# Loop bounds of the pipelined chunk loop and the semaphore waits at the start of each chunk in the scalar and tensor engine programs

A Trainium2 kernel in raw Bass, reviewed for correctness before it was run.

## The reference

~~~python
import numpy as np
import jax
import jax.numpy as jnp
def _softmax(x, axis=-1):
    return jax.nn.softmax(x, axis=axis)
def _gelu(x):
    return jax.nn.gelu(x, approximate=True)
def _silu(x):
    return jax.nn.silu(x)
def _sigmoid(x):
    return jax.nn.sigmoid(x)
def _layernorm(x, axis=-1, eps=1e-05):
    m = jnp.mean(x, axis=axis, keepdims=True)
    v = jnp.var(x, axis=axis, keepdims=True)
    return (x - m) / jnp.sqrt(v + eps)
def _scatter_add(tgt, idx, src, axis=0):
    return tgt.at[idx].add(src)
def _segment_sum(src, seg, n):
    return jax.ops.segment_sum(src, seg, n)
kernel_name = 'mk_adaln_ffn_d1_seqx_r4_86e2f0'
def setup_inputs(seed: int=0):
    np.random.seed(seed)
    _w = jnp.asarray
    def _rec_inputs():
        import jax
        import jax.numpy as jnp
        _rk = jax.random.key(seed)
        x = -7.109e-05 + 0.9999 * jax.random.normal(jax.random.fold_in(_rk, 1), (8, 256, 1024), jnp.float32)
        _lenS = 256 - jax.random.randint(jax.random.fold_in(_rk, 7), (8,), 0, max(1, 256 // 4) + 1, jnp.int32)
        _lenS2 = 256 - jax.random.randint(jax.random.fold_in(_rk, 8), (8,), 0, max(1, 256 // 4) + 1, jnp.int32)
        itok_B_0_15 = jax.random.randint(jax.random.fold_in(_rk, 11), (8,), 0, 16, jnp.int32)
        return (x, itok_B_0_15)
    x, itok_B_0_15 = _rec_inputs()
    def _L0_cond_setup():
        import jax, jax.numpy as jnp
        import numpy as np
        MAX_LORAS = 16
        IN, OUT = (1024, 1024)
        B, S = (8, 512)
        key = jax.random.key(seed)
        k1, k2, k3 = jax.random.split(key, 3)
        x = jax.random.normal(k1, (B, S, IN), dtype=jnp.float32)
        adapter_ids = jax.random.randint(k2, (B,), 0, MAX_LORAS)
        weight = jax.random.normal(k3, (MAX_LORAS, OUT, IN), dtype=jnp.float32) * 0.02
        return {'x': x, 'adapter_ids': adapter_ids, 'weight': weight}
    _L0_cond_all = _L0_cond_setup()
    _L0_cond_in = {k: v for k, v in _L0_cond_all.items() if k in ('weight',)}
    del _L0_cond_all
    def _L0_ffn_setup():
        import jax, jax.numpy as jnp
        import numpy as np
        B, L, H, Dh, M = (4, 512, 16, 64, 256)
        D = H * Dh
        key = jax.random.key(seed)
        kx, ku, kd, kp = jax.random.split(key, 4)
        x = jax.random.normal(kx, (B, L, D), dtype=jnp.float32)
        up = jax.random.normal(ku, (H, Dh, M), dtype=jnp.float32)
        down = jax.random.normal(kd, (H, M, Dh), dtype=jnp.float32)
        perm = jax.random.permutation(kp, D)
        return {'x': x, 'up': up, 'down': down, 'perm': perm}
    _L0_ffn_all = _L0_ffn_setup()
    _L0_ffn_in = {k: v for k, v in _L0_ffn_all.items() if k in ('up', 'down', 'perm')}
    del _L0_ffn_all
    return {'x': x, 'itok_B_0_15': itok_B_0_15, 'L0_cond_weight': _L0_cond_in['weight'], 'L0_ffn_up': _L0_ffn_in['up'], 'L0_ffn_down': _L0_ffn_in['down'], 'L0_ffn_perm': _L0_ffn_in['perm']}
def reference(x, itok_B_0_15, L0_cond_weight, L0_ffn_up, L0_ffn_down, L0_ffn_perm):
    import jax
    import jax.numpy as jnp
    def _L0_cond_ref(x, adapter_ids, weight):
        import jax, jax.numpy as jnp
        import numpy as np
        MAX_LORAS = 16
        IN, OUT = (1024, 1024)
        B, S = (8, 512)
        w = weight[adapter_ids]
        return jnp.einsum('bsi,boi->bso', x, w)
    def _L0_ffn_ref(x, up, down, perm):
        import jax, jax.numpy as jnp
        import numpy as np
        B, L, H, Dh, M = (4, 512, 16, 64, 256)
        D = H * Dh
        b, l, Dm = x.shape
        h, d = (up.shape[0], up.shape[1])
        unperm = jnp.argsort(perm)
        t = x.reshape(b * l, Dm)
        t = t[:, perm]
        t = t.reshape(b * l, h, d)
        t = jnp.einsum('bhd,hdm->bhm', t, up)
        t = jax.nn.gelu(t, approximate=False)
        t = jnp.einsum('bhm,hmd->bhd', t, down)
        t = t.reshape(b * l, h * d)
        t = t[:, unperm]
        out = t.reshape(b, l, Dm)
        return out
    x = x + _L0_ffn_ref(_L0_cond_ref(x, itok_B_0_15, L0_cond_weight), L0_ffn_up, L0_ffn_down, L0_ffn_perm)
    return x
_drawn_inputs = setup_inputs
def setup_inputs(seed=0):
    import zlib
    import numpy as np
    out = dict(_drawn_inputs(seed))
    spreads = {}
    factors = {}
    for name, (base, spread) in spreads.items():
        noise = np.random.default_rng([zlib.crc32(name.encode()), seed]).standard_normal(out[name].shape)
        drawn = base * np.exp(spread * noise) if base else spread * noise
        out[name] = jnp.asarray(drawn.astype(out[name].dtype))
    for name, factor in factors.items():
        out[name] = (out[name] * factor).astype(out[name].dtype)
    return out
~~~

## The kernel before

This version passed the check below.

~~~python
from contextlib import ExitStack
import numpy as np
import concourse.bass as bass
from concourse import mybir
F32 = mybir.dt.float32
F32R = mybir.dt.float32r
I32 = mybir.dt.int32
ALU = mybir.AluOpType
ACT = mybir.ActivationFunctionType
P = 128
B, S, D = 8, 256, 1024
NW = 16
H, DH, M = 16, 64, 256
KT = D // P
OU = 256
OT = OU // P
LPB = D // OU
BC = 2
CH = B // BC
TOK = BC * S
LU = BC * LPB
FU = H // 2
MT = M // P
HALF = KT // 2
WRAW, WS, XS = 4, 2, 2
TG, SS, HS, XR, YS = 4, 2, 2, 8, 2
LAG = 3
PROLOGUE = [("L", i) for i in range(LU)]
BODY = [("L", 0)]
for _i in range(1, LU):
    BODY += [("L", _i), ("F", _i - 1)]
BODY += [("F", FU - 1)]
EPILOGUE = [("F", i) for i in range(FU)]
def build(nc, x_cols, x_rows, w, up, down, perm, ids, out_rows):
    y_rows = nc.dram_tensor("y_rows", [CH * D, TOK], F32, kind="Internal").ap()
    ctx = ExitStack()
    with ctx:
        def sb(name, shape, dt):
            return ctx.enter_context(nc.sbuf_tensor(name, shape, dt))
        def pb(name, shape):
            return ctx.enter_context(nc.psum_tensor(name, shape, F32))
        def sem(name):
            return ctx.enter_context(nc.semaphore(name))
        ids_sb = sb("ids_sb", [1, B], I32)
        idx = sb("idx", [P, CH, FU], I32)
        w_raw = sb("w_raw", [P, WRAW, KT, OU], F32)
        w_hi = sb("w_hi", [P, WS, KT, OU], F32R)
        w_lo = sb("w_lo", [P, WS, KT, OU], F32R)
        x_raw = sb("x_raw", [P, KT, S], F32)
        x_hi = sb("x_hi", [P, XS, KT, S], F32R)
        x_lo = sb("x_lo", [P, XS, KT, S], F32R)
        up_hi = sb("up_hi", [P, H, M], F32R)
        up_lo = sb("up_lo", [P, H, M], F32R)
        down_sb = sb("down_sb", [P, H, MT, DH], F32)
        y_out = sb("y_out", [P, YS, OT, S], F32)
        t_raw = sb("t_raw", [P, TG, TOK], F32)
        t_split = sb("t_split", [P, SS, 2, TOK], F32R)
        hidden = sb("hidden", [P, HS, 2, MT, TOK], F32)
        rows = sb("rows", [P, XR, TOK], F32)
        up_raw = hidden[:, :, :, :, :].rearrange("p s h m t -> p (s h m t)").rearrange("p (h m) -> p h m", h=H)
        ps_y = [pb(f"ps_y{i}", [P, OT, S]) for i in range(2)]
        ps_up = [pb(f"ps_up{i}", [P, MT, TOK]) for i in range(2)]
        ps_dn = [pb(f"ps_dn{i}", [P, TOK]) for i in range(2)]
        ids_in = sem("ids_in")
        perm_in = sem("perm_in")
        w_in = [sem(f"w_in{i}") for i in range(WRAW)]
        x_in = sem("x_in")
        up_in = sem("up_in")
        down_in = sem("down_in")
        y_parked = [sem(f"y_parked{i}") for i in range(YS)]
        t_in = [sem(f"t_in{i}") for i in range(TG)]
        rows_in = [sem(f"rows_in{i}") for i in range(XR)]
        out_written = [sem(f"out_written{i}") for i in range(XR)]
        idx_ready = sem("idx_ready")
        w_hi_done = sem("w_hi_done")
        w_lo_done = sem("w_lo_done")
        x_hi_done = sem("x_hi_done")
        x_lo_done = sem("x_lo_done")
        up_hi_done = sem("up_hi_done")
        up_lo_done = sem("up_lo_done")
        lora_done = sem("lora_done")
        y_copied = sem("y_copied")
        t_hi_done = sem("t_hi_done")
        t_lo_done = sem("t_lo_done")
        up_done = sem("up_done")
        gelu_done = sem("gelu_done")
        down_done = sem("down_done")
        added = sem("added")
        block = ctx.enter_context(nc.Block())
        def over_chunks(eng, steps):
            steps(0, None, True)
            with eng.Fori(0, CH - 2) as c:
                steps(c + 1, c, True)
            steps(CH - 1, CH - 2, False)
            steps(None, CH - 1, False)
        def plan(lora, ffn):
            return BODY if lora is not None and ffn is not None else PROLOGUE if ffn is None else EPILOGUE
        @block.sync
        def _(sp):
            sp.dma_start(ids_sb[:, :], ids).then_inc(ids_in, 16)
            sp.dma_start(idx[:, 0, :], perm).then_inc(perm_in, 16)
            sp.wait_ge(ids_in, 16)
            def loads(chunk):
                for r in range(BC):
                    b = BC * chunk + r
                    if not isinstance(b, int) or b > 0:
                        sp.wait_ge(x_lo_done, b)
                    sp.dma_start(x_raw[:, :, :], x_cols[bass.ds(b, 1), :, :, :].rearrange("a p k s -> (a p) k s")).then_inc(x_in, 16)
                    adapter = sp.value_load(ids_sb[0:1, bass.ds(b, 1)], min_val=0, max_val=NW - 1)
                    for q in range(LPB):
                        i = LPB * r + q
                        g = LU * chunk + i
                        if not isinstance(g, int) or g >= WRAW:
                            sp.wait_ge(w_lo_done, 2 * (g - WRAW + 1))
                        sp.dma_start(w_raw[:, i % WRAW, :, :],
                                     w[bass.ds(adapter * LPB + q, 1), :, :, :].rearrange("a p k o -> (a p) k o")).then_inc(w_in[i % WRAW], 16)
            loads(0)
            for part in range(2):
                sp.dma_start(up_raw[part * DH:(part + 1) * DH, :, :], up).then_inc(up_in, 16)
            sp.dma_start(down_sb[:, :, :, :], down).then_inc(down_in, 16)
            with sp.Fori(1, CH) as chunk:
                loads(chunk)
        @block.gpsimd
        def _(pool):
            pool.wait_ge(perm_in, 16)
            for chunk in range(1, CH):
                nc.gpsimd.tensor_scalar(idx[:, chunk, :], idx[:, 0, :], D * chunk, None, ALU.add).then_inc(idx_ready, 1)
            pool.wait_ge(idx_ready, CH - 1)
            for chunk in range(CH):
                def rows_of(i):
                    return bass.IndirectOffsetOnAxis(ap=idx[:, chunk, i:i + 1], axis=0)
                def scatter(i):
                    pool.wait_ge(added, FU * chunk + i + 1)
                    nc.gpsimd.indirect_dma_start(out_rows, rows_of(i), rows[:, i, :], None).then_inc(out_written[i], 16)
                for s in range(YS):
                    pool.wait_ge(y_parked[s], 16 * (LU // YS) * (chunk + 1))
                for i in range(FU):
                    f = FU * chunk + i
                    if f >= TG:
                        pool.wait_ge(t_lo_done, f - TG + 1)
                    nc.gpsimd.indirect_dma_start(t_raw[:, i % TG, :], None, y_rows[0:D * (chunk + 1), :], rows_of(i)).then_inc(t_in[i % TG], 16)
                    if chunk > 0:
                        pool.wait_ge(out_written[i], 16 * chunk)
                    nc.gpsimd.indirect_dma_start(rows[:, i, :], None, x_rows, rows_of(i)).then_inc(rows_in[i], 16)
                    if i >= LAG:
                        scatter(i - LAG)
                for i in range(FU - LAG, FU):
                    scatter(i)
            for s in range(XR):
                pool.wait_ge(out_written[s], 16 * CH)
        @block.scalar
        def _(act):
            def w_high(chunk, i):
                g = LU * chunk + i
                act.wait_ge(w_in[i % WRAW], 16 * ((LU // WRAW) * chunk + i // WRAW + 1))
                if not isinstance(g, int) or g >= WS:
                    act.wait_ge(lora_done, g - WS + 1)
                for n in range(2):
                    k = slice(n * HALF, (n + 1) * HALF)
                    nc.scalar.activation(w_hi[:, i % WS, k, :], w_raw[:, i % WRAW, k, :], ACT.Copy).then_inc(w_hi_done, 1)
            def x_high(b, slot):
                act.wait_ge(x_in, 16 * (b + 1))
                if not isinstance(b, int) or b >= XS:
                    act.wait_ge(lora_done, LPB * (b - XS + 1))
                nc.scalar.activation(x_hi[:, slot, :, :], x_raw[:, :, :], ACT.Copy).then_inc(x_hi_done, 1)
            def y_away(chunk, i):
                g = LU * chunk + i
                row, tok = (i % LPB) * OU, (i // LPB) * S
                act.wait_ge(lora_done, g + 1)
                if not isinstance(g, int) or g >= YS:
                    act.wait_ge(y_parked[i % YS], 16 * ((LU // YS) * chunk + i // YS))
                nc.scalar.activation(y_out[:, i % YS, :, :], ps_y[i % 2][:, :, :], ACT.Copy).then_inc(y_copied, 1)
                act.wait_ge(y_copied, g + 1)
                act.dma_start(y_rows[bass.ds(D * chunk + row, OU), tok:tok + S].rearrange("(o p) s -> p o s", o=OT),
                              y_out[:, i % YS, :, :]).then_inc(y_parked[i % YS], 16)
            def t_high(chunk, i):
                act.wait_ge(t_in[i % TG], 16 * ((FU // TG) * chunk + i // TG + 1))
                act.wait_ge(up_done, 2 * (FU * chunk + max(i - SS + 1, 0)))
                nc.scalar.activation(t_split[0:DH, i % SS, 0, :], t_raw[0:DH, i % TG, :], ACT.Copy).then_inc(t_hi_done, 1)
                nc.scalar.activation(t_split[DH:P, i % SS, 1, :], t_raw[DH:P, i % TG, :], ACT.Copy).then_inc(t_hi_done, 1)
            def gelu(chunk, i):
                act.wait_ge(down_done, FU * chunk + max(i - HS + 1, 0))
                for h in range(2):
                    act.wait_ge(up_done, 2 * (FU * chunk + i) + h + 1)
                    nc.scalar.activation(hidden[:, i % HS, h, :, :], ps_up[h][:, :, :], ACT.Gelu).then_inc(gelu_done, 1)
            x_high(0, 0)
            w_high(0, 0)
            def steps(lora, ffn, more):
                if lora is None:
                    t_high(ffn, 0)
                for kind, i in plan(lora, ffn):
                    if kind == "L":
                        if i + 1 < LU:
                            w_high(lora, i + 1)
                        elif more:
                            w_high(lora + 1, 0)
                        if i == 2:
                            x_high(BC * lora + 1, 1)
                        if i == 2 + LPB and more:
                            x_high(BC * lora + 2, 0)
                        if ffn is not None and i == 1:
                            t_high(ffn, 0)
                        y_away(lora, i)
                        if ffn is None and i in (3, 4):
                            act.wait_ge(up_in, 32)
                            h = slice((i - 3) * H // 2, (i - 2) * H // 2)
                            nc.scalar.activation(up_hi[:, h, :], up_raw[:, h, :], ACT.Copy).then_inc(up_hi_done, 1)
                    else:
                        if i + 1 < FU:
                            t_high(ffn, i + 1)
                        if not isinstance(ffn, int):
                            act.wait_ge(up_lo_done, 2)
                        gelu(ffn, i)
            over_chunks(act, steps)
        @block.vector
        def _(dve):
            def w_low(chunk, i):
                g = LU * chunk + i
                for n in range(2):
                    k = slice(n * HALF, (n + 1) * HALF)
                    dve.wait_ge(w_hi_done, 2 * g + n + 1)
                    nc.vector.tensor_tensor(w_lo[:, i % WS, k, :], w_raw[:, i % WRAW, k, :],
                                            w_hi[:, i % WS, k, :].bitcast(F32), ALU.subtract).then_inc(w_lo_done, 1)
            def x_low(b, slot):
                dve.wait_ge(x_hi_done, b + 1)
                nc.vector.tensor_tensor(x_lo[:, slot, :, :], x_raw[:, :, :], x_hi[:, slot, :, :].bitcast(F32),
                                        ALU.subtract).then_inc(x_lo_done, 1)
            def t_low(chunk, i):
                f = FU * chunk + i
                dve.wait_ge(t_hi_done, 2 * (f + 1))
                nc.vector.tensor_tensor(t_split[DH:P, i % SS, 0, :], t_raw[0:DH, i % TG, :],
                                        t_split[0:DH, i % SS, 0, :].bitcast(F32), ALU.subtract)
                nc.vector.tensor_tensor(t_split[0:DH, i % SS, 1, :], t_raw[DH:P, i % TG, :],
                                        t_split[DH:P, i % SS, 1, :].bitcast(F32), ALU.subtract).then_inc(t_lo_done, 1)
            def add_x(chunk, i):
                f = FU * chunk + i
                dve.wait_ge(rows_in[i], 16 * (chunk + 1))
                dve.wait_ge(down_done, f + 1)
                nc.vector.tensor_tensor(rows[:, i, :], ps_dn[i % 2][:, :], rows[:, i, :], ALU.add).then_inc(added, 1)
            x_low(0, 0)
            w_low(0, 0)
            def steps(lora, ffn, more):
                if lora is None:
                    t_low(ffn, 0)
                for kind, i in plan(lora, ffn):
                    if kind == "L":
                        if i + 1 < LU:
                            w_low(lora, i + 1)
                        elif more:
                            w_low(lora + 1, 0)
                        if i == 2:
                            x_low(BC * lora + 1, 1)
                        if i == 2 + LPB and more:
                            x_low(BC * lora + 2, 0)
                        if ffn is not None and i == 1:
                            t_low(ffn, 0)
                        if ffn is None and i in (3, 4):
                            dve.wait_ge(up_hi_done, i - 2)
                            h = slice((i - 3) * H // 2, (i - 2) * H // 2)
                            nc.vector.tensor_tensor(up_lo[:, h, :], up_raw[:, h, :], up_hi[:, h, :].bitcast(F32),
                                                    ALU.subtract).then_inc(up_lo_done, 1)
                    else:
                        if i + 1 < FU:
                            t_low(ffn, i + 1)
                        if i > 0:
                            add_x(ffn, i - 1)
                if ffn is not None:
                    add_x(ffn, FU - 1)
            over_chunks(dve, steps)
        @block.tensor
        def _(pe):
            def lora_unit(chunk, i):
                g = LU * chunk + i
                xs, ws = i // LPB, i % WS
                if i % LPB == 0:
                    pe.wait_ge(x_lo_done, BC * chunk + xs + 1)
                if not isinstance(g, int) or g >= 2:
                    pe.wait_ge(y_copied, g - 1)
                for o in range(OT):
                    col = slice(o * P, (o + 1) * P)
                    for k in range(KT):
                        if o == 0 and k % HALF == 0:
                            pe.wait_ge(w_lo_done, 2 * g + k // HALF + 1)
                        acc = ps_y[i % 2][:, o, :]
                        nc.tensor.matmul(acc, w_hi[:, ws, k, col], x_hi[:, xs, k, :], start=(k == 0), stop=False)
                        nc.tensor.matmul(acc, w_hi[:, ws, k, col], x_lo[:, xs, k, :], start=False, stop=False)
                        last = nc.tensor.matmul(acc, w_lo[:, ws, k, col], x_hi[:, xs, k, :], start=False, stop=(k == KT - 1))
                last.then_inc(lora_done, 1)
            def up_unit(chunk, i):
                f = FU * chunk + i
                pe.wait_ge(t_lo_done, f + 1)
                for h in range(2):
                    pe.wait_ge(gelu_done, 2 * FU * chunk + max(2 * (i - 1) + h + 1, 0))
                    for m in range(MT):
                        col = slice(m * P, (m + 1) * P)
                        nc.tensor.matmul(ps_up[h][:, m, :], up_hi[:, 2 * i + h, col], t_split[:, i % SS, h, :], start=True, stop=False)
                        last = nc.tensor.matmul(ps_up[h][:, m, :], up_lo[:, 2 * i + h, col], t_split[:, i % SS, h, :], start=False, stop=True)
                    last.then_inc(up_done, 1)
            def down_unit(chunk, i):
                f = FU * chunk + i
                pe.wait_ge(gelu_done, 2 * (f + 1))
                pe.wait_ge(added, FU * chunk + max(i - 1, 0))
                for m in range(MT):
                    for h in range(2):
                        last = nc.tensor.matmul(ps_dn[i % 2][h * DH:(h + 1) * DH, :], down_sb[:, 2 * i + h, m, :],
                                                hidden[:, i % HS, h, m, :], start=(m == 0), stop=(m == MT - 1))
                last.then_inc(down_done, 1)
            def steps(lora, ffn, more):
                for kind, i in plan(lora, ffn):
                    if kind == "L":
                        lora_unit(lora, i)
                    else:
                        up_unit(ffn, i)
                        if i > 0:
                            down_unit(ffn, i - 1)
                if ffn is None:
                    pe.wait_ge(up_lo_done, 2)
                    pe.wait_ge(down_in, 16)
                else:
                    down_unit(ffn, FU - 1)
            over_chunks(pe, steps)
def kernel(x, itok_B_0_15, L0_cond_weight, L0_ffn_up, L0_ffn_down, L0_ffn_perm):
    import concourse.bacc as bacc
    from concourse.bass_utils import run_bass_kernel_spmd
    x, w = np.asarray(x), np.asarray(L0_cond_weight)
    up, down = np.asarray(L0_ffn_up), np.asarray(L0_ffn_down)
    perm, ids = np.asarray(L0_ffn_perm), np.asarray(itok_B_0_15)
    arrays = {
        "x_cols": x.reshape(B, S, KT, P).transpose(0, 3, 2, 1),
        "x_rows": x.reshape(CH, BC, S, D).transpose(0, 3, 1, 2).reshape(CH * D, TOK),
        "w": w.reshape(NW * LPB, OU, KT, P).transpose(0, 3, 2, 1),
        "up": up.transpose(1, 0, 2),
        "down": down.reshape(H, MT, P, DH).transpose(2, 0, 1, 3),
        "perm": perm.reshape(FU, P).T,
        "ids": ids.reshape(1, B),
    }
    arrays = {n: np.ascontiguousarray(a) for n, a in arrays.items()}
    nc = bacc.Bacc("TRN2", target_bir_lowering=False, num_devices=1)
    aps = [nc.dram_tensor(n, a.shape, mybir.dt.from_np(a.dtype), kind="ExternalInput").ap() for n, a in arrays.items()]
    out = nc.dram_tensor("out_rows", [CH * D, TOK], F32, kind="ExternalOutput").ap()
    build(nc, *aps, out)
    got = run_bass_kernel_spmd(nc, [arrays], core_ids=[0]).results[0]["out_rows"]
    return got.reshape(CH, D, BC, S).transpose(0, 2, 3, 1).reshape(B, S, D)
~~~

## The change

The middle chunks run in a hardware loop whose counter is now the LoRA chunk itself, with the FFN one chunk behind it. Waits for the first one or two FFN units of a chunk, whose thresholds only restate what the previous chunk already waited for, are left out. Inside the loop this spares register-computed waits on the scalar and tensor queues; the arithmetic of the kernel is unchanged.

~~~diff
--- before.py
+++ after.py
@@ -88,10 +88,10 @@
         added = sem("added")
         block = ctx.enter_context(nc.Block())
         def over_chunks(eng, steps):
             steps(0, None, True)
-            with eng.Fori(0, CH - 2) as c:
-                steps(c + 1, c, True)
+            with eng.Fori(1, CH - 1) as c:
+                steps(c, c - 1, True)
             steps(CH - 1, CH - 2, False)
             steps(None, CH - 1, False)
         def plan(lora, ffn):
             return BODY if lora is not None and ffn is not None else PROLOGUE if ffn is None else EPILOGUE
@@ -174,13 +174,17 @@
                 act.dma_start(y_rows[bass.ds(D * chunk + row, OU), tok:tok + S].rearrange("(o p) s -> p o s", o=OT),
                               y_out[:, i % YS, :, :]).then_inc(y_parked[i % YS], 16)
             def t_high(chunk, i):
                 act.wait_ge(t_in[i % TG], 16 * ((FU // TG) * chunk + i // TG + 1))
-                act.wait_ge(up_done, 2 * (FU * chunk + max(i - SS + 1, 0)))
+                if i >= SS:
+                    act.wait_ge(up_done, 2 * (FU * chunk + i - SS + 1))
                 nc.scalar.activation(t_split[0:DH, i % SS, 0, :], t_raw[0:DH, i % TG, :], ACT.Copy).then_inc(t_hi_done, 1)
                 nc.scalar.activation(t_split[DH:P, i % SS, 1, :], t_raw[DH:P, i % TG, :], ACT.Copy).then_inc(t_hi_done, 1)
             def gelu(chunk, i):
-                act.wait_ge(down_done, FU * chunk + max(i - HS + 1, 0))
+                if i >= HS:
+                    act.wait_ge(down_done, FU * chunk + i - HS + 1)
+                elif isinstance(chunk, int):
+                    act.wait_ge(down_done, FU * chunk)
                 for h in range(2):
                     act.wait_ge(up_done, 2 * (FU * chunk + i) + h + 1)
                     nc.scalar.activation(hidden[:, i % HS, h, :, :], ps_up[h][:, :, :], ACT.Gelu).then_inc(gelu_done, 1)
             x_high(0, 0)
@@ -289,18 +293,20 @@
             def up_unit(chunk, i):
                 f = FU * chunk + i
                 pe.wait_ge(t_lo_done, f + 1)
                 for h in range(2):
-                    pe.wait_ge(gelu_done, 2 * FU * chunk + max(2 * (i - 1) + h + 1, 0))
+                    if i > 0:
+                        pe.wait_ge(gelu_done, 2 * (FU * chunk + i - 1) + h + 1)
                     for m in range(MT):
                         col = slice(m * P, (m + 1) * P)
                         nc.tensor.matmul(ps_up[h][:, m, :], up_hi[:, 2 * i + h, col], t_split[:, i % SS, h, :], start=True, stop=False)
                         last = nc.tensor.matmul(ps_up[h][:, m, :], up_lo[:, 2 * i + h, col], t_split[:, i % SS, h, :], start=False, stop=True)
                     last.then_inc(up_done, 1)
             def down_unit(chunk, i):
                 f = FU * chunk + i
                 pe.wait_ge(gelu_done, 2 * (f + 1))
-                pe.wait_ge(added, FU * chunk + max(i - 1, 0))
+                if i > 1:
+                    pe.wait_ge(added, FU * chunk + i - 1)
                 for m in range(MT):
                     for h in range(2):
                         last = nc.tensor.matmul(ps_dn[i % 2][h * DH:(h + 1) * DH, :], down_sb[:, 2 * i + h, m, :],
                                                 hidden[:, i % HS, h, m, :], start=(m == 0), stop=(m == MT - 1))
~~~

## The check

The check is the build for the chip, then a run in the instruction-level simulator with its race detector on. The run must end, and the outputs must be finite and agree with the reference within bounds. The ways it can end:

A. it passes
B. a data race: two accesses to the same memory (SBUF, PSUM or DRAM) that nothing orders, a PSUM bank conflict among them
C. a semaphore race: a wait that different increments can meet, or an increment or clear that is not ordered with a wait and can change what the wait sees
D. deadlock or hang: instructions wait on each other for ever, whether the build finds the cycle, the simulator stops, or the run times out
E. NaN or inf turns up in an output or on the way
F. wrong values: finite, but they differ from the reference by more than the check allows
G. a read of memory that was never written or still holds another tile's data, or an access out of bounds
H. the build refuses the kernel: no space, an operand or instruction that the hardware rules do not allow, or a check of the builder such as low-precision accumulation
I. the chip stops the program with an error

## The review, before the run

**Loop bounds.** `CH` is 4. The old loop `Fori(0, CH - 2)` gave (lora, ffn) = (1,0), (2,1). `Fori(1, CH - 1)` with `steps(c, c - 1, True)` gives the same two pairs. The sync engine already uses `Fori(1, CH)` with an exclusive end, and expressions such as `g - WRAW + 1` already subtract from loop values. `c - 1` is never negative. `ffn` is still not an `int` in the loop, so `act.wait_ge(up_lo_done, 2)` still guards the `up_raw` alias of `hidden`.

**Thresholds that stay.**
- `t_high` at i=2 waits for `2*(8c+1)`, as before.
- `gelu` at i=2 waits for `8c+1`, as before.
- `up_unit` at i≥1 waits for `2*(8c+i-1)+h+1`, which equals the old value.
- `down_unit` at i=2 waits for `8c+1`, as before.

Only the cases where the old `max` gave 0 change. Each is a slot reused across a chunk boundary.

**`hidden`, slots 0 and 1 (least trusted).** In the loop, `gelu(1,0)` and `gelu(1,1)` no longer wait for `down_done >= 8`. They overwrite what `down_unit(0,6)` and `down_unit(0,7)` read. `gelu(1,0)` still waits for `up_done >= 17`, which only `up_unit(1,0)` can supply. On PE, the previous step ends with `down_unit(ffn, FU - 1)`, and `up_unit(1,0)` follows two LoRA units later. The TensorE page of the Trainium skill says matmuls start and end in program order, so count 17 implies both readers have finished. The earlier version already depends on this order, because one `last.then_inc` covers a whole unit. The integer chunks 2 and 3 keep the wait, which is redundant there and can be met: 16 and 24 `down_unit`s have been issued by then.

**`t_split`, slots 0 and 1.** `t_high(c,0)` and `t_high(c,1)` overwrite what `up_unit(c-1,6)` and `up_unit(c-1,7)` read. Earlier on ACT, `gelu(c-1,7)` with h=1 waited for `up_done >= 16c`, exactly the dropped threshold. The DVE halves follow through `t_hi_done`.

**`ps_up`.** `up_unit(c,0)` overwrites banks read by `gelu(c-1,7)`. PE has just run `down_unit(c-1,7)`, which waited for `gelu_done >= 2*(8(c-1)+8) = 16c`. That is the dropped value, so there is no bank conflict.

**`ps_dn`.** `down_unit(c,0)` and `down_unit(c,1)` overwrite what `add_x(c-1,6)` and `add_x(c-1,7)` read, and PE no longer waits for `added >= 8c`. Before them PE runs `up_unit(c,0)`, which waits for `t_lo_done >= 8c+1`. Only `t_low(c,0)` gives that count. On DVE it comes after both adds: in `BODY` at L1 of the next step, and in the epilogue at the head of `steps`, after `add_x(ffn, FU - 1)`. In-order completion on DVE is already relied on, since the first subtract of `t_low` carries no increment.

**First trip.** For chunk 0 the dropped thresholds were all 0. `ps_up`, `ps_dn` and `t_split` have no earlier user. `hidden` is guarded by `up_lo_done`.

**Semaphore counts.** No increment changed. Per chunk: `up_done` 16, `gelu_done` 16, `down_done` 8, `added` 8, `t_lo_done` 8. Each has one incrementing engine. Removing waits cannot add a cycle.

**DMA and DRAM.** `y_parked`, `t_in`, `rows_in` and `out_written` are untouched. `bass.ds(D * chunk + row, OU)` in the loop reaches at most row 3072 of 4096.

**Numerics, layouts and uninitialised reads.** Operands, `start` flags and the hi/lo split are unchanged.

The remaining risk is a race detector that would not carry order through an engine's program order. The earlier version needs the same inference in several places.

Chances: A 92%, B 4%, C 1%, D 1%, E 0%, F 0.5%, G 0.5%, H 1%, I 0%.

Forecast: A.

## The result

The version passed the check.

## Which parts matter

Each of these was run through the same check:

- the change without its part at lines 178 to 178 (from `act.wait_ge(up_done, 2 * (FU * chunk + max(i - SS + 1, 0)))`) of the kernel before: passed the check
- the change without its part at lines 182 to 182 (from `act.wait_ge(down_done, FU * chunk + max(i - HS + 1, 0))`) of the kernel before: passed the check
- the change without its part at lines 293 to 293 (from `pe.wait_ge(gelu_done, 2 * FU * chunk + max(2 * (i - 1) + h + 1, 0))`) of the kernel before: passed the check

## Why

The full change passed. Every wait it removes has a threshold that another wait, ahead of the guarded write, already guarantees. In the table-like list below, c is the FFN chunk, and each old threshold is a multiple of the per-chunk count.

**Loop bounds.** With `CH` = 4, `Fori(0, CH - 2)` with `steps(c + 1, c, True)` and `Fori(1, CH - 1)` with `steps(c, c - 1, True)` both give (1,0) and (2,1). `ffn` stays a loop expression there, so `act.wait_ge(up_lo_done, 2)` is still emitted.

**`hidden`.** `gelu(c,0)` and `gelu(c,1)` overwrite the slots read by `down_unit(c-1,6)` and `down_unit(c-1,7)`. In the loop the wait for `down_done` at 8c is gone. `gelu(c,0)` still waits for `up_done` at 16c+1, which comes from `up_unit(c,0)`. That unit stands after `down_unit(c-1,7)` in the tensor program.

There is also a route through semaphores. `add_x(c-1,7)` executes `dve.wait_ge(down_done, f + 1)`, which is 8c. `t_low(c,0)` follows it on the vector engine and brings `t_lo_done` to 8c+1. `up_unit(c,0)` waits for that count with `pe.wait_ge(t_lo_done, f + 1)`.

**`t_split`.** The dropped wait was `up_done` at 16c. `gelu(c-1,7)` at h=1 waits for `2 * (8(c-1) + 7) + 2` = 16c, earlier on the same engine.

**`ps_up`.** The dropped wait was `gelu_done` at 16c. `down_unit(c-1,7)`, earlier on the tensor engine, waits for `pe.wait_ge(gelu_done, 2 * (f + 1))` = 16c.

**`ps_dn`.** The dropped wait was `added` at 8c. `up_unit(c,0)` needs `t_lo_done` at 8c+1, and `t_low(c,0)` comes after `add_x(c-1,7)` in the vector program. The pool engine's wait on `added` is unchanged.

**Slips that could have broken it (from reading, not run).**
- With `if i > 1:` in `up_unit`, `up_unit(c,1)` would have no wait on `gelu_done`. Its `t_lo_done` count of 8c+2 depends on `t_high(c,1)`, which the scalar engine issues before `gelu(c,0)`. The LoRA unit in between waits only on copies and splits issued before that Gelu too. Matmuls could then overwrite `ps_up` while Gelu reads it. The Trainium skill's page "PSUM — Partial Sum Buffer" says such an overlap on one bank and quadrant raises an error and gives the reader wrong data.
- With the `added` wait dropped for every i, `down_unit(c,7)` would be loose from `add_x(c,5)`, which reads the same `ps_dn` bank. The last vector count it depends on comes from `t_low(c,7)`, and that stands ahead of `add_x(c,5)`.

**What the runs with a part left out show.** Restoring the old wait in `t_high`, in `gelu` or in `up_unit`, with the rest of the change in place, passed each time. That fits waits that were redundant: putting one back neither mends nor breaks anything.

**What is not settled.** The `down_unit` part and the loop bounds were not reverted alone (not run). The wait kept under `elif isinstance(chunk, int)` looks redundant by the same reasoning, but no version without it was run. No run separates whether the race detector accepted `hidden` through tensor program order or through the vector route. No timing is shown, so the saving is not measured.

## On a chip

The Trainium skill's page "VectorE: DVE Perf Modes" says the next op does not start until the pipe is empty, except that an op that is not held starts earlier, and denies that this makes same-engine data visible, a case that this reuse of a buffer already read does not need. No chip run is shown, so any speed gain is open there.

## The review in hindsight

The forecast was right. The deciding step was to list the cases where the old `max` gave 0, treat each as a slot reused across a chunk boundary, and find an earlier wait with the same number or a chain that implies it. Examples are "Earlier on ACT, `gelu(c-1,7)` with h=1 waited for `up_done >= 16c`" and the `gelu_done` wait of `down_unit(c-1,7)` for `ps_up`.

One argument, the one for `hidden`, named least trusted, was right but could have been stronger. The review closed it by tensor program order alone: "count 17 implies both readers have finished". A second route was in the code. `add_x(0,7)` waits for `down_done` at 8, `t_low(1,0)` follows it on the vector engine, and `up_unit(1,0)` waits for that split. The review used the last part of this route for `ps_dn` but did not carry it to `hidden`. Doing so would have eased the remaining doubt about the detector for that buffer.

## What to carry to other kernels

When a change removes semaphore waits, put the real count into each removed threshold and find the earlier wait, on the same engine or along a chain, that already guarantees it. Do this separately for every slot reused across an iteration boundary, and check the order of instructions on the engine in the middle of the chain, and whether their completion, not just their issue, is ordered there. A run with one old wait restored that still passes does not show that this wait was redundant; the run of the full change, without it, is the evidence, and it does not reach the waits that the change kept.
